# A change to a kernel

A Trainium2 kernel in raw Bass. Each change is traced through the code before it is run; then its result is given, and at the end why.

## The inputs

From the reference program:

~~~python
kernel_name = 'mk_gnn_preln_d4_gnn_r8_6a350a'
~~~

The reference program's inputs, by name, type and shape:

~~~text
x: float32 [6250, 128]
src: int32 [100000]
dst: int32 [100000]
L0_gnn_W1: float32 [3, 128, 128]
L0_gnn_b1: float32 [3, 128]
L0_gnn_W2: float32 [3, 128, 128]
L0_gnn_b2: float32 [3, 128]
L0_gnn_g: float32 [3, 2, 128]
L0_gnn_be: float32 [3, 2, 128]
L0_gnn_rm: float32 [3, 2, 128]
L0_gnn_rv: float32 [3, 2, 128]
L1_gnn_W_msg: float32 [128, 128]
L1_gnn_b_msg: float32 [128]
L1_gnn_W_att: float32 [256, 1]
L1_gnn_b_att: float32 [1]
L1_gnn_W_ih: float32 [384, 128]
L1_gnn_b_ih: float32 [384]
L1_gnn_W_hh: float32 [384, 128]
L1_gnn_b_hh: float32 [384]
L1_gnn_gamma: float32 [128]
L1_gnn_beta: float32 [128]
L2_gnn_enc_w1: float32 [128, 128]
L2_gnn_enc_b1: float32 [128]
L2_gnn_enc_w2: float32 [128, 128]
L2_gnn_enc_b2: float32 [128]
L2_gnn_conv_w: float32 [5, 128, 128]
L2_gnn_gru_wih: float32 [384, 128]
L2_gnn_gru_whh: float32 [384, 128]
L2_gnn_gru_bih: float32 [384]
L2_gnn_gru_bhh: float32 [384]
L2_gnn_dec_w1: float32 [128, 128]
L2_gnn_dec_b1: float32 [128]
L2_gnn_dec_w2: float32 [128, 128]
L2_gnn_dec_b2: float32 [128]
L3_gnn_W: float32 [128, 128]
L3_gnn_b: float32 [128]
~~~

## The kernel

This version passes the check below. Parts that the changes do not touch are left out, as marked.

~~~python
# ... lines 1 to 4 stand in the diff
F32 = mybir.dt.float32
BF16 = mybir.dt.bfloat16
U8 = mybir.dt.uint8
U16 = mybir.dt.uint16
I16 = mybir.dt.int16
F16 = mybir.dt.float16
F32R = mybir.dt.float32r
I32 = mybir.dt.int32
# ... lines 13 to 15 left out
N = 6250
E = 100000
D = 128
P = 128
NB = -(-N // P)
NP = NB * P
SLAB_BLOCKS = 7
NSLAB = NB // SLAB_BLOCKS
SLAB = SLAB_BLOCKS * P
CW = 448
NCH = NP // CW
SLOTS = 7
LN_EPS = 1e-5
HIGH_BITS = -(1 << 12)
assert NB % SLAB_BLOCKS == 0 and NP % CW == 0 and NCH % 2 == 0 and SLAB == 2 * CW and NB % SLOTS == 0
PARTS = [(0, 4), (4, 3)]
PAIR = 2 * P
NCHUNK = (NB + 1) // 2
ROW = NCHUNK * PAIR
HALF_CHUNKS = [(0, 13), (13, 12)]
HALF_COLS = [3200, 3072]
HALF_BYTES = 13 * PAIR
LEAD = [P, 0]
MM_CHUNKS = [[(128, 384), (512, 512), (1024, 512), (1536, 512), (2048, 512), (2560, 512), (3072, 256)],
             [(512 * c, 512) for c in range(6)]]
WIDENERS = [[("scalar", 0, 3), ("vector", 3, 2), ("vector", 5, 2)],
# ... lines 42 to 47 stand in the diff
PAD_KEY = 0x28000000
MAGIC = float(3 << 22)
EDGE_P, EDGE_L = 125, 800
LOG_FREE = 10
FREE = 1 << LOG_FREE
NKEYS = P * FREE
NBUCKET = NB * NCHUNK
BG = -(-NBUCKET // P)
TILE = 256
SLOT_KEYS = P + 1
RUN = 8
# ... lines 59 to 62 left out
GROUP = 8
TROWS = 112
TCH = 7
NT = TROWS * TCH
NG = NT // GROUP
GW = GROUP * P
# ... lines 69 to 71 left out
PLANES = 3
# ... lines 73 to 77 left out
def stage(nc, *names, credited=()):
# ... lines 79 to 90 left out
def scratch(nc, ctx, name, shape, dt=F32):
    return ctx.enter_context(nc.sbuf_tensor(f"{name}_{nc.next_id()}", shape, dt))
class Count:
    def __init__(self, engine, sem):
        self.engine, self.sem, self.n = engine, sem, 0
    def up(self):
        self.n += 1
        return 1
class Sorter:
    def __init__(self, ch):
        self.ch, self.e = ch, ch.engine
# ... lines 102 to 105 left out
    def stage(self, source, target, bit, c0=0, c1=FREE):
        (a, b), (lo, hi) = (self.halves(t[:, c0:c1], bit) for t in (source, target))
        self.e.tensor_tensor(lo, a, b, ALU.min).then_inc(self.ch.sem, self.ch.up())
        self.e.tensor_tensor(hi, a, b, ALU.max).then_inc(self.ch.sem, self.ch.up())
    def turn(self, source, target, bit, c0=0, c1=FREE, falls=True):
# ... lines 111 to 120 left out
def sort_edges(nc, net, src, dst, many, hot, loads):
    ps = net.ps
    matrices, vectors, directs, x = loads
# ... lines 124 to 128 left out
    with ExitStack() as tmp, stage(nc, *names) as (block, s):
        def sb(name, shape, dt=F32):
            return scratch(nc, tmp, name, shape, dt)
# ... lines 132 to 134 left out
        high = sb("e_high", [EDGE_P, 2, EDGE_L], I32)
        low = sb("e_low", [EDGE_P, 2, EDGE_L])
        field = sb("field", [EDGE_P, EDGE_L], I32)
        A = [sb(f"lines{b}", [P, FREE]) for b in (0, 1)]
        B = [sb(f"columns{b}", [P, FREE]) for b in (0, 1)]
# ... lines 140 to 330 left out
        def _(e):
            for n, ends in enumerate((src, dst)):
                v = ends.rearrange("(p l) -> p l", l=EDGE_L)
                for p0, p1 in ((0, 112), (112, EDGE_P)):
                    e.dma_start(edges[p0:p1, n, :], v[p0:p1, :]).then_inc(s["edges"], 16)
            e.wait_ge(s["dve"], sorted_at[0])
            e.dma_start(keys_dram.rearrange("(p l) -> p l", l=FREE), A[1][:, :]).then_inc(s["kout"], 16)
            e.wait_ge(s["kout"], 16)
# ... lines 339 to 404 left out
def fill_counts(nc, net, count, hot):
    ps = net.ps
    row_of, codes_by, orders_by, marks_by = hot
    PER = 8
# ... lines 409 to 411 left out
        apart = [scratch(nc, tmp, f"apart{u}", [P, P // RUN, NCHUNK * RUN], I16) for u in (0, 1)]
        right = [scratch(nc, tmp, f"right{u}", [P, P // RUN, NCHUNK, RUN], BF16) for u in (0, 1)]
        rows = [scratch(nc, tmp, f"count_rows{u}", [P, NCHUNK * P], U16) for u in (0, 1)]
# ... lines 415 to 425 left out
                e.tensor_tensor(apart[u][:, :, :], marks_by[:, :, :], of_block(codes_by, k, RUN), ALU.bitwise_xor).then_inc(s["apart"], 1)
# ... lines 427 to 454 left out
        def _(e):
            for k in range(NB):
                e.wait_ge(s["out"], groups * (k + 1))
                e.dma_start(count[k * P:(k + 1) * P, :], rows[k % 2][:, :].bitcast(U8)).then_inc(s[f"stored{k % 2}"], 16)
            e.wait_ge(s["stored0"], 16 * (NB - NB // 2))
            e.wait_ge(s["stored1"], 16 * (NB // 2))
def count_anything(nc, net, src, dst, count, more):
    ps = net.ps
# ... lines 463 to 466 left out
        def sb(name, shape, dt):
            return scratch(nc, ctx, name, shape, dt)
        ends = sb("ends", [TROWS, 2, TCH * P], I32)
        near = sb("g_near", [TROWS, 2, TCH * P], F32)
        high = sb("g_high", [TROWS, 2, TCH * P], I32)
# ... lines 472 to 477 left out
        rows = [sb(f"rows{b}", [P, GW], F32) for b in (0, 1)]
# ... lines 479 to 481 left out
        where = sb("where", [P, GROUP], I32)
# ... lines 483 to 498 left out
            def _(e):
                load_ends(e, 1, dst)
            @block.gpsimd
            def _(e):
                e.iota(order_i[:, :, :], pattern=[[P, GROUP], [-1, GW]], base=0, channel_multiplier=1)\
                    .then_inc(s["ord"], 1)
                e.iota(dump_i[:, :], pattern=[[P, GROUP]], base=NP << SRC_SHIFT, channel_multiplier=1)\
                    .then_inc(s["ord"], 1)
# ... lines 507 to 553 left out
            def _(e):
                e.wait_ge(s["keys"], 1)
                for c in range(TCH):
                    if c >= 2:
                        e.wait_ge(s["dve"], before_copies[0] + c - 1)
                    e.transpose(ps[:, c % 2, 0:TROWS], place[:, 0, c * P:(c + 1) * P].bitcast(F32),
                                net.ident[0:TROWS, 0:TROWS]).then_inc(s["tr"], 1)
# ... lines 561 to 616 left out
    with ExitStack() as ctx:
        width = HALF_BYTES
        wide = scratch(nc, ctx, "g_wide", [P, width])
        whole_i = scratch(nc, ctx, "whole_i", [P, width], I32)
        digit = scratch(nc, ctx, "digit", [P, width], I32)
        cut = [scratch(nc, ctx, f"cut{p}", [P, width], U8) for p in range(PLANES)]
        with nc.Fori(0, NB) as k:
            for half in (0, 1):
                n, lead = HALF_COLS[half], LEAD[half]
                size = n + lead
                with stage(nc, "dve", "load", "cut", "stored") as (block, s):
                    @block.sync
                    def _(e):
                        e.dma_start(wide[:, lead:size], table[bass.ds(k * P, P), half * HALF_COLS[0]:half * HALF_COLS[0] + n])\
                            .then_inc(s["load"], 16)
                        e.wait_ge(s["cut"], 1)
                        for p in range(PLANES):
                            to = count[bass.ds(k * P, P), half * HALF_BYTES:half * HALF_BYTES + size] if p == 0 else \
                                more[bass.ds(k * P + (p - 1) * NP, P), half * HALF_BYTES:half * HALF_BYTES + size]
                            e.dma_start(to, cut[p][:, 0:size]).then_inc(s["stored"], 16)
                        e.wait_ge(s["stored"], PLANES * 16)
                    @block.vector
                    def _(e):
                        ch = Count(e, s["dve"])
                        if lead:
                            e.memset(wide[:, 0:lead], 0.0).then_inc(ch.sem, ch.up())
                        e.wait_ge(s["load"], 16)
                        e.wait_ge(ch.sem, ch.n) if lead else None
                        e.tensor_copy(whole_i[:, 0:size], wide[:, 0:size]).then_inc(ch.sem, ch.up()); e.wait_ge(ch.sem, ch.n)
                        for p in range(PLANES):
                            e.tensor_scalar(digit[:, 0:size], whole_i[:, 0:size], 8 * p, 255, ALU.logical_shift_right,
                                            ALU.bitwise_and).then_inc(ch.sem, ch.up()); e.wait_ge(ch.sem, ch.n)
                            e.tensor_copy(cut[p][:, 0:size].rearrange("p (t f u) -> p t u f", u=2, f=P),
# ... lines 650 to 656 stand in the diff
        row_of, code_of = sb("row_of", [P, BG * P], BF16), sb("code_of", [P, BG * P], I16)
        orders_by = sb("orders_by", [P, P, NCHUNK], BF16)
        marks_by = sb("marks_by", [P, P // RUN, NCHUNK * RUN], I16)
        sort_edges(nc, net, src, dst, many,
                   (row_of, code_of, sb("order", [P, P], BF16), sb("codes", [P, P], I16), orders_by, marks_by), loads)
        codes_by = sb("codes_by", [P, NBUCKET * RUN], I16)
        def spread(e, done):
            e.copy(codes_by[:, :].rearrange("p (b q) -> p b q", q=RUN),
                   code_of[:, 0:NBUCKET].rearrange("p (b a) -> p b a", a=1).to_broadcast([P, NBUCKET, RUN])).then_inc(done, 1)
# ... lines 666 to 675 stand in the diff
        sb = self.sb
        self.hT = sb("hT", [P, NP])
        self.xN = sb("xN", [P, NP])
        self.ident = sb("ident", [P, P])
        self.zero = sb("zero", [P, 512], BF16)
# ... lines 681 to 694 stand in the diff
    def rsqrt(ch, y, var, root, t):
        e = ch.engine
        e.reciprocal(y, root).then_inc(ch.sem, ch.up()); e.wait_ge(ch.sem, ch.n)
        e.tensor_tensor(t, y, y, ALU.mult).then_inc(ch.sem, ch.up()); e.wait_ge(ch.sem, ch.n)
        e.scalar_tensor_tensor(t, var, LN_EPS, t, ALU.add, ALU.mult).then_inc(ch.sem, ch.up()); e.wait_ge(ch.sem, ch.n)
        e.tensor_scalar(t, t, -0.5, 1.5, ALU.mult, ALU.add).then_inc(ch.sem, ch.up()); e.wait_ge(ch.sem, ch.n)
        e.tensor_tensor(y, y, t, ALU.mult).then_inc(ch.sem, ch.up()); e.wait_ge(ch.sem, ch.n)
    def norm(self, add, before=None):
        nc, ps = self.nc, self.ps
        names = ["passed", "dve", "stats", "root", "before"] + pairs("cut", "normed")
        credited = pairs(*["turned", "added"] * add, "turned_h", "stored")
        with ExitStack() as tmp, stage(nc, *names, credited=credited) as (block, s):
# ... lines 707 to 711 left out
            root = scratch(nc, tmp, "root", [P, NB])
            inv = scratch(nc, tmp, "inv", [P, NB])
            tmp1 = scratch(nc, tmp, "tmp1", [P, NB])
            def cols(i, u):
                b0, nb = PARTS[u]
                return bass.ds(i * SLAB + b0 * P, nb * P)
            @block.tensor
            def _(e):
                if add:
                    with e.Fori(0, NSLAB) as i:
                        for u, (_, nb) in enumerate(PARTS):
# ... lines 723 to 726 left out
                            for b in range(nb):
                                ins = e.transpose(ps[:, u, b * P:(b + 1) * P], self.part[u][:, b * P:(b + 1) * P],
# ... lines 729 to 807 left out
        nc, ps = self.nc, self.ps
        with stage(nc, "passed", "dve", *pairs("cut"), credited=pairs("made", "taken")) as (block, s):
            def cols(i, u):
                b0, nb = PARTS[u]
                return bass.ds(i * SLAB + b0 * P, nb * P)
            @block.scalar
            def _(e):
                with e.Fori(0, NSLAB) as i:
                    for u in (0, 1):
                        e.wait_ge(s[f"made{u}"], i + 1)
                        e.sem_inc(s["passed"])
                        e.copy(self.part[u][:, :], self.hT[:, cols(i, u)]).then_inc(s[f"cut{u}"], 1)
# ... lines 820 to 854 left out
    def stream_counts(self, e, s, plane=0):
        table, row = self.count_rows(plane)
# ... lines 857 to 869 left out
    def aggregate(self, w=None, add_self=False, load=(), prepare_act=None, prepare_dve=None):
        self.sum_over(0, w, add_self, load, prepare_act, prepare_dve)
        self.other_planes(self.sum_over)
    def sum_over(self, plane, w=None, add_self=False, load=(), prepare_act=None, prepare_dve=None):
        nc, ps = self.nc, self.ps
        turns = NB // SLOTS
        first = plane == 0
# ... lines 877 to 882 left out
        with ExitStack() as tmp, stage(nc, *names, credited=credited) as (block, s):
# ... lines 884 to 887 left out
            def cols(i, u):
                b0, nb = PARTS[u]
                return bass.ds(i * SLAB + b0 * P, nb * P)
# ... lines 891 to 1023 left out
            def _(e):
# ... lines 1025 to 1028 left out
                def turn(t, kk, next_slab, half):
# ... lines 1030 to 1042 left out
                if prepare_act is not None:
                    e.wait_ge(s["small"], 16 * len(load))
                    prepare_act(e, s["root"])
            @block.vector
            def _(e):
                def turn(t, kk, next_slab, half):
                    for j in range(SLOTS):
                        if first and isinstance(t, int) or next_slab:
                            for u, (b0, _) in enumerate(PARTS):
                                if j == b0:
                                    e.wait_ge(s[f"kept{u}"], kk + 1 + 1)
                                    e.sem_inc(s["passed"])
                        e.tensor_scalar(high[:, j, :], node_block(kk, j).bitcast(I32), HIGH_BITS, None,
                                        ALU.bitwise_and).then_inc(s[f"high{j}"], 1)
                        widen(e, "vector", t, j, half)
                run(e, turn, end=lambda half: take(e, half, shares[1]))
                if prepare_dve is not None:
# ... lines 1060 to 1069 stand in the diff
        credited = pairs(*[f"mm{n}_" for n in range(L)], *[f"act{n}_" for n in range(1, L + 1)])
        with stage(nc, "passed", "act", *pairs("act0_"), credited=credited) as (block, s):
            mid = [[self.room(2 * n + u) for u in (0, 1)] for n in range(L)]
            def cols(i, u):
                return bass.ds(i * (2 * CW) + u * CW, CW)
            @block.tensor
            def _(e):
                with e.Fori(0, NCH // 2) as i:
# ... lines 1078 to 1112 left out
        nc, ps = self.nc, self.ps
        with stage(nc, "passed", "dve", "act", *pairs("mm", "rz", "new"), credited=pairs("pre", "next")) as (block, s):
            r, z, pre, new = [[self.room(2 * n + u) for u in (0, 1)] for n in range(4)]
            def cols(i, u):
                return bass.ds(i * (2 * CW) + u * CW, CW)
# ... lines 1118 to 1180 left out
        nc, ps = self.nc, self.ps
        with stage(nc, "passed", *pairs("mm"), credited=pairs("out")) as (block, s):
            def cols(i, u):
                return bass.ds(i * (2 * CW) + u * CW, CW)
            @block.tensor
            def _(e):
                with e.Fori(0, NCH // 2) as i:
                    for u in (0, 1):
                        e.wait_ge(s[f"out{u}"], i + 1)
                        e.sem_inc(s["passed"])
                        e.matmul(ps[:, u, 0:CW], w_rep, self.hT[:, cols(i, u)], start=True, stop=True)\
                            .then_inc(s[f"mm{u}"], 1)
            @block.vector
            def _(e):
                with e.Fori(0, NCH // 2) as i:
                    for u in (0, 1):
                        e.wait_ge(s[f"mm{u}"], i + 1)
                        e.sem_inc(s["passed"])
                        e.tensor_copy(scores[:, cols(i, u)], ps[:, u, 0:CW]).then_inc(s[f"out{u}"], 1)
    def attend(self, msg, scores, source_scores, gate_room, plane=0):
        nc, ps = self.nc, self.ps
# ... lines 1202 to 1211 left out
            def _(e):
                self.stream_counts(e, s, plane)
# ... lines 1214 to 1297 left out
            def sb(n, shape):
                return scratch(nc, tmp, n, shape)
            stats, mv = sb("bn_st", [P, parts, 6]), sb("bn_mv", [P, 2])
            root, inv, t, scale, shift = (sb(f"bn_{n}", [P, 1]) for n in ("root", "inv", "t", "scale", "shift"))
# ... lines 1302 to 1318 left out
            def _(e):
                e.wait_ge(s["stats"], parts + 1)
                e.activation(root[:, :], mv[:, 1:2], ACT.Sqrt, bias=self.eps[:, 0:1]).then_inc(s["root"], 1)
                e.wait_ge(s["inv"], 1)
                with e.Fori(0, NSLAB) as i:
                    e.activation(self.hT[:, bass.ds(i * SLAB, SLAB)], self.hT[:, bass.ds(i * SLAB, SLAB)], ACT.Identity,
                                 scale=scale[:, 0:1], bias=shift[:, 0:1]).then_inc(s["done"], 1)
                e.wait_ge(s["done"], NSLAB)
    def finish(self, out):
        nc, ps = self.nc, self.ps
        with stage(nc, "passed", "store", *pairs("cut"), credited=pairs("turned", "added")) as (block, s):
            def cols(i, u):
                b0, nb = PARTS[u]
                return bass.ds(i * SLAB + b0 * P, nb * P)
            @block.scalar
            def _(e):
                with e.Fori(0, NSLAB) as i:
                    for u in (0, 1):
                        e.wait_ge(s[f"turned{u}"], i + 1)
                        e.sem_inc(s["passed"])
                        e.copy(self.part[u][:, :], self.hT[:, cols(i, u)]).then_inc(s[f"cut{u}"], 1)
            @block.tensor
            def _(e):
                with e.Fori(0, NSLAB) as i:
                    for u, (_, nb) in enumerate(PARTS):
# ... lines 1344 to 1347 left out
                        for b in range(nb):
                            ins = e.transpose(ps[:, u, b * P:(b + 1) * P], self.part[u][:, b * P:(b + 1) * P],
# ... lines 1350 to 1352 left out
            def _(e):
                with e.Fori(0, NSLAB) as i:
                    for u, (b0, nb) in enumerate(PARTS):
                        e.wait_ge(s[f"turned{u}"], i + 2)
                        e.sem_inc(s["passed"])
                        e.tensor_tensor(self.xN[:, cols(i, u)], ps[:, u, 0:nb * P], self.xN[:, cols(i, u)], ALU.add)\
                            .then_inc(s[f"added{u}"], 1)
            @block.sync
            def _(e):
# ... lines 1362 to 1364 left out
                for i in range(NSLAB):
                    c0, c1 = i * SLAB, (i + 1) * SLAB
                    e.wait_ge(s["added0"], i + 2)
                    e.wait_ge(s["added1"], i + 2)
                    for p0, p1 in ((0, 112), (112, FULL_P)):
                        e.dma_start(whole[p0:p1, c0:c1], self.xN[p0:p1, c0:c1]).then_inc(s["store"], 16)
                        stores += 1
                    if c0 < FULL_K * P:
                        c1 = min(c1, FULL_K * P)
# ... lines 1374 to 1379 stand in the diff
    with ExitStack() as ctx:
        net = Net(nc, ctx)
        sb = net.sb
        many = sb("many", [P, 1], I32)
        def gates(m):
            return [m[g * D:(g + 1) * D, :] for g in range(3)]
        names, matrices = {}, []
        for key, blocks in (("1ih", gates(a["L1_gnn_W_ih"])), ("1hh", gates(a["L1_gnn_W_hh"])),
# ... lines 1388 to 1396 left out
        b1i, b1h, b1s = sb("b1i", [P, 3]), sb("b1h", [P, 3]), sb("b1s", [P, 3])
        b2i, b2h, b2s = sb("b2i", [P, 3]), sb("b2h", [P, 3]), sb("b2s", [P, 3])
        gam, bet, e1, e2, d1, d2, b3 = (sb(n, [P, 1]) for n in ("gam", "bet", "e1", "e2", "d1", "d2", "b3"))
        w_att = sb("w_att", [P, 2])
        b_att = sb("b_att", [P, 1])
        b_msg = sb("b_msg", [P, D])
        w_msg = sb("w_msg", [P, D + 1])
        att_rep = sb("att_rep", [P, P])
        vectors = [(b1i[:, :], three(a["L1_gnn_b_ih"])), (b1h[:, :], three(a["L1_gnn_b_hh"])),
                   (b2i[:, :], three(a["L2_gnn_gru_bih"])), (b2h[:, :], three(a["L2_gnn_gru_bhh"])),
                   (gam[:, :], column(a["L1_gnn_gamma"])), (bet[:, :], column(a["L1_gnn_beta"])),
                   (e1[:, :], column(a["L2_gnn_enc_b1"])), (e2[:, :], column(a["L2_gnn_enc_b2"])),
                   (d1[:, :], column(a["L2_gnn_dec_b1"])), (d2[:, :], column(a["L2_gnn_dec_b2"])),
                   (b3[:, :], column(a["L3_gnn_b"])),
                   (w_msg[:, D:D + 1], a["L1_gnn_W_att"][0:D, :]),
                   (w_att[:, :], a["L1_gnn_W_att"].rearrange("(g p) o -> p (g o)", p=P)),
# ... lines 1413 to 1483 stand in the diff
    nc = bacc.Bacc("TRN2", target_bir_lowering=False, num_devices=1)
    arrays, aps = {}, {}
    for name, value in inputs.items():
        value = np.ascontiguousarray(value)
        arrays[f"in_{name}"] = value
        aps[name] = nc.dram_tensor(f"in_{name}", value.shape, mybir.dt.from_np(value.dtype), kind="ExternalInput").ap()
    out = nc.dram_tensor("out", (N, D), F32, kind="ExternalOutput").ap()
# ... lines 1491 to 1493 left out
~~~

## The check

Each version is built for the chip and then run in the instruction-level simulator with its race detector on. The run must end, and the outputs must be finite and agree with the reference within bounds. A version can fail by a data race, a semaphore race, a deadlock, NaN or inf, wrong values, a read of memory that it has not written, or a refusal by the build. The simulator fills memory that was never written with NaN and refuses most reads of bytes that still belong to an earlier tile. The race detector takes semaphore waits and drains, with what follows from them, as order. Queue order serves between TensorE's matmuls and transposes, except in the row-tile case below; on another engine it does not order a compute instruction's write after an earlier compute instruction's read, whatever the distance. It also counts as data races, when nothing orders them, two engines on one PSUM bank and 32-partition quadrant, reads included; two matmuls from different row tiles of one tiling mode into one bank and quadrant; and two Pool instructions in which different Q7 cores both read or both write the same 16 partitions, the cores being counted from each operand's start partition. A wait on an engine's compute instruction covers its earlier compute instructions. Most reads of SBUF or PSUM bytes last written under another tensor's name are refused, padding included.

## Change 1, to the kernel above

~~~diff
--- before.py
+++ after.py
@@ -1,4 +1,6 @@
+from collections import defaultdict
 from contextlib import ExitStack, contextmanager
+from dataclasses import dataclass
 import numpy as np
 import concourse.bass as bass
 from concourse import mybir
@@ -42,6 +44,20 @@
             [("scalar", 0, 3), ("vector", 3, 2), ("vector", 5, 1)]]
 MOST_BANKS = 7
 FULL_P, FULL_K = divmod(N, NB)
+THIRDS = [(0, 19), (19, 16), (35, 14)]
+THIRD_PAIRS = [(0, 10), (10, 8), (18, 7)]
+SUMS = [[(128, 384), (512, 512), (1024, 512), (1536, 512), (2048, 512)],
+        [(0, 512), (512, 512), (1024, 512), (1536, 512)],
+        [(0, 512), (512, 512), (1024, 512), (1536, 256)]]
+BY_ACT = [1024, 768, 768]
+ROW_BYTES = 10 * PAIR
+ROW_SLOTS = 9
+WIDE_SLOTS = 3
+CUT_SLOTS = 3
+HEAD = 6
+TAKE_AT = 1
+LAG = 4
+EVERY = 4
 def first_column(half):
     return half * HALF_COLS[0] - LEAD[half]
 KEY_BASE = 0x20000000
@@ -650,7 +666,7 @@
                                           digit[:, 0:size].rearrange("p (t u f) -> p t u f", u=2, f=P))\
                                 .then_inc(ch.sem, ch.up()); e.wait_ge(ch.sem, ch.n)
                         e.sem_inc(s["cut"])
-def build_counts(nc, net, src, dst, count, more, many, loads, meanwhile):
+def build_counts(nc, net, src, dst, count, many, loads, meanwhile):
     with ExitStack() as ctx:
         def sb(name, shape, dt):
             return scratch(nc, ctx, name, shape, dt)
@@ -666,10 +682,6 @@
             return 1
         meanwhile(spread)
         fill_counts(nc, net, count, (row_of, codes_by, orders_by, marks_by))
-    flag = nc.values_load(many[0:1, 0:1], min_val=0, max_val=1)
-    with nc.If(flag > 0):
-        count_anything(nc, net, src, dst, count, more)
-    return flag
 class Net:
     def __init__(self, nc, ctx):
         self.nc, self.ctx = nc, ctx
@@ -681,14 +693,22 @@
         self.eps = sb("eps", [P, 1])
         self.part = [sb(f"part{u}", [P, nb * P]) for u, (_, nb) in enumerate(PARTS)]
         self.ps = ctx.enter_context(nc.psum_tensor("ps", [P, 8, 512], F32))
-    def use_counts(self, count, more, many):
-        sb = self.sb
-        self.count, self.more, self.many = count, more, many
-        self.aggT = sb("aggT", [P, NP])
-        self.hN = sb("hN", [P, NP + HALF_BYTES])
-        self.ring = sb("ring", [P, SLOTS, HALF_BYTES], U8)
+    def use_counts(self, ctx, count, more):
+        self.count, self.more = count, more
+        self.aggT = scratch(self.nc, ctx, "aggT", [P, NP])
+        self.hN = scratch(self.nc, ctx, "hN", [P, 2 * NP])
+        self.ring = scratch(self.nc, ctx, "ring", [P, SLOTS, HALF_BYTES], U8)
     def sb(self, name, shape, dt=F32):
         return self.ctx.enter_context(self.nc.sbuf_tensor(name, shape, dt))
+    def reload(self, x):
+        with stage(self.nc, "x") as (block, s):
+            @block.sync
+            def _(e):
+                e.dma_start(self.xN[0:112, :], x[0:112 * NB, :].rearrange("(p k) f -> p (k f)", k=NB)).then_inc(s["x"], 16)
+                e.dma_start(self.xN[112:FULL_P, :], x[112 * NB:FULL_P * NB, :].rearrange("(p k) f -> p (k f)", k=NB)).then_inc(s["x"], 16)
+                e.dma_start(self.xN[FULL_P:P, 0:FULL_K * P], x[FULL_P * NB:N, :].rearrange("(a k) f -> a (k f)", a=1))\
+                    .then_inc(s["x"], 16)
+                e.wait_ge(s["x"], 48)
     def room(self, n):
         return self.hN[:, n * CW:(n + 1) * CW]
     @staticmethod
@@ -1060,10 +1080,8 @@
                     e.wait_ge(s["root"], 1)
                     prepare_dve(Count(e, s["dve"]))
     def other_planes(self, body):
-        nc = self.nc
-        with nc.If(self.many > 0):
-            for plane in range(1, PLANES):
-                body(plane)
+        for plane in range(1, PLANES):
+            body(plane)
     def dense(self, source, layers, target, first_relu=False):
         nc, ps = self.nc, self.ps
         L = len(layers)
@@ -1374,6 +1392,290 @@
                         e.dma_start(rest[:, c0:c1], self.xN[FULL_P:P, c0:c1]).then_inc(s["store"], 16)
                         stores += 1
                 e.wait_ge(s["store"], 16 * stores)
+@dataclass(frozen=True)
+class Gru:
+    w_in: list
+    w_state: list
+    b_in: list
+    b_state: list
+    b_sum: list
+@dataclass(frozen=True)
+class Chunk:
+    first: int
+    blocks: int
+    layer: int
+    third: int
+    at: int
+    turn: int
+    lane: int
+    apart: int
+    product: int
+    made: int
+    @property
+    def cols(self):
+        return slice(self.first * P, (self.first + self.blocks) * P)
+    @property
+    def size(self):
+        return self.blocks * P
+class Flow:
+    def __init__(self, net, layers, weights=None, add_self=False):
+        self.net, self.layers, self.weights, self.add_self = net, layers, weights, add_self
+        self.gated = isinstance(layers[0], Gru)
+        self.total = 3 * len(layers) * NB
+        self.head, self.chunks = [], []
+        self.need = [[0] * NB for _ in layers]
+        made = 0
+        for q in range(3):
+            for b, n in self.chunk_blocks(q):
+                made += 1
+                self.head.append(Chunk(b, n, -1, -1, b - HEAD, -1, 0, 0, b - HEAD, made))
+        for n in range(len(layers)):
+            for q in range(3):
+                third = 3 * n + q
+                base, tail = (third + 1) * NB, third + 1 == 3 * len(layers)
+                for j, (b, nb) in enumerate(self.chunk_blocks(q)):
+                    at = base + (TAKE_AT + 1 + 2 * j if tail else 1 + EVERY * j)
+                    made += n + 1 < len(layers)
+                    self.chunks.append(Chunk(b, nb, n, third, at, len(self.chunks) + 1, j % 2 if tail else 0, int(tail and j > 0),
+                                             at + LAG if n + 1 < len(layers) else -HEAD - 1, made))
+        self.starting, self.turning = defaultdict(list), defaultdict(list)
+        for c in self.chunks:
+            self.starting[c.at].append(c)
+        for c in self.head + self.chunks:
+            self.turning[c.product].append(c)
+            if c.layer + 1 < len(layers):
+                for b in range(c.first, c.first + c.blocks):
+                    self.need[c.layer + 1][b] = c.made
+        self.steps = range(-HEAD, self.chunks[-1].at + LAG + WIDE_SLOTS + 1)
+    @staticmethod
+    def chunk_blocks(q):
+        b0, n = THIRDS[q]
+        return [(0, 1)] * (q == 0) + [(b, 2) for b in range(b0 + (q == 0), b0 + n, 2)]
+    @staticmethod
+    def where(g):
+        return g // (3 * NB), g // NB % 3, g % NB
+    def takes(self, third):
+        n = len(SUMS[third % 3])
+        return (range(n), range(0)) if self.add_self else (range(0, n, 2), range(1, n, 2))
+    def taken(self, third, upto):
+        done = [sum(len(self.takes(t)[i]) for t in range(third)) for i in (0, 1)]
+        return [done[i] + sum(c < upto for c in self.takes(third)[i]) for i in (0, 1)]
+    def run(self):
+        net, nc, ps = self.net, self.net.nc, self.net.ps
+        total, gated, layers, add_self = self.total, self.gated, self.layers, self.add_self
+        L = 0 if gated else len(layers[0])
+        last_third = 3 * len(layers)
+        SOURCE = 7
+        names = [f"row{j}" for j in range(ROW_SLOTS)] + [
+            "high", "hi", "lo", "wide_act", "wide_dve", "used", "summed", "took_dve", "took_act", "product", "kept",
+            "first", "second", "mid", "gates", "rz", "pre", "new", "next", "dve"]
+        with ExitStack() as tmp, stage(nc, *names) as (block, s):
+            wide = scratch(nc, tmp, "wide", [P, WIDE_SLOTS, ROW_BYTES], F32R)
+            high = scratch(nc, tmp, "high", [P, CUT_SLOTS, P], I32)
+            hi = scratch(nc, tmp, "hi", [P, CUT_SLOTS, P], F32R)
+            lo = scratch(nc, tmp, "lo", [P, CUT_SLOTS, P], F32R)
+            room = [[scratch(nc, tmp, f"room{i}{u}", [P, PAIR]) for u in (0, 1)] for i in range(3 if gated else 1)]
+            rows = net.ring[:, :, :].rearrange("p j f -> p (j f)")[:, 0:ROW_SLOTS * ROW_BYTES].rearrange("p (j f) -> p j f", f=ROW_BYTES)
+            def source(layer, k, n=1):
+                c = layer % 2 * NP + k * P
+                return net.hN[:, c:c + n * P]
+            def sums_at(q, c):
+                w0, size = SUMS[q][c]
+                o = THIRDS[q][0] * P + w0 - (P if q == 0 else 0)
+                return slice(o, o + size)
+            def widen(copy, g, c0, c1):
+                _, q, _ = self.where(g)
+                return copy(wide[:, g % WIDE_SLOTS, c0:c1].rearrange("p (t u f) -> p t u f", u=2, f=P),
+                            rows[:, g % ROW_SLOTS, c0:c1].rearrange("p (t f u) -> p t u f", u=2, f=P))
+            @block.sync
+            def _(e):
+                for g in range(total):
+                    _, q, k = self.where(g)
+                    if g >= ROW_SLOTS:
+                        e.wait_ge(s["wide_act"], g - ROW_SLOTS + 1)
+                        e.wait_ge(s["wide_dve"], g - ROW_SLOTS + 1)
+                    t0, nt = THIRD_PAIRS[q]
+                    e.dma_start(rows[:, g % ROW_SLOTS, 0:nt * PAIR], net.count[k * P:(k + 1) * P, t0 * PAIR:(t0 + nt) * PAIR])\
+                        .then_inc(s[f"row{g % ROW_SLOTS}"], 16)
+                e.wait_ge(s["wide_act"], total)
+                e.wait_ge(s["wide_dve"], total)
+            @block.gpsimd
+            def _(e):
+                for g in range(total):
+                    n, q, k = self.where(g)
+                    e.wait_ge(s["high"], g + 1)
+                    if g >= CUT_SLOTS:
+                        e.wait_ge(s["used"], g - CUT_SLOTS + 1)
+                    e.tensor_tensor(lo[:, g % CUT_SLOTS, :], source(n, k), high[:, g % CUT_SLOTS, :].bitcast(F32), ALU.subtract)\
+                        .then_inc(s["lo"], 1)
+            @block.tensor
+            def _(e):
+                for g in self.steps:
+                    if 0 <= g < total:
+                        n, q, k = self.where(g)
+                        e.wait_ge(s["hi"], g + 1)
+                        e.wait_ge(s["lo"], g + 1)
+                        e.wait_ge(s["wide_act"], g + 1)
+                        early = True
+                        for c, (w0, size) in enumerate(SUMS[q]):
+                            if early and w0 + size > BY_ACT[q]:
+                                e.wait_ge(s["wide_dve"], g + 1)
+                                early = False
+                            if k == 0 and g:
+                                dve, act = self.taken(g // NB - 1, c + 1)
+                                e.wait_ge(s["took_dve"], dve)
+                                if act:
+                                    e.wait_ge(s["took_act"], act)
+                            for part in (hi, lo):
+                                ins = e.matmul(ps[:, c, 0:size], part[:, g % CUT_SLOTS, :], wide[:, g % WIDE_SLOTS, w0:w0 + size],
+                                               start=k == 0 and part is hi, stop=k == NB - 1 and part is lo,
+                                               skip_group_check=True)
+                            if k == NB - 1 and c + 1 < len(SUMS[q]):
+                                ins.then_inc(s["summed"], 1)
+                        ins.then_inc(s["used"], 1)
+                    for c in self.starting[g]:
+                        dve, act = self.taken(c.third, MOST_BANKS)
+                        e.wait_ge(s["took_dve"], dve)
+                        if act:
+                            e.wait_ge(s["took_act"], act)
+                        bank = 0 if c.lane else 5
+                        if gated:
+                            gru = layers[c.layer]
+                            if c.turn > 1 + c.apart:
+                                e.wait_ge(s["rz"], 2 * (c.turn - 1 - c.apart))
+                                e.wait_ge(s["pre"], c.turn - 1 - c.apart)
+                            for g_ in (0, 1):
+                                o = ps[:, bank, g_ * PAIR:g_ * PAIR + c.size]
+                                e.matmul(o, gru.w_in[g_], net.aggT[:, c.cols], start=True, stop=False)
+                                e.matmul(o, gru.w_state[g_], net.hT[:, c.cols], start=False, stop=True)
+                            e.matmul(ps[:, bank + 1, PAIR:PAIR + c.size], gru.w_state[2], net.hT[:, c.cols], start=True, stop=True)
+                            e.matmul(ps[:, bank + 1, 0:c.size], gru.w_in[2], net.aggT[:, c.cols], start=True, stop=True)\
+                                .then_inc(s["gates"], 1)
+                        else:
+                            if c.turn > 1 + c.apart:
+                                e.wait_ge(s["mid" if L > 1 else "next"], c.turn - 1 - c.apart)
+                            e.matmul(ps[:, bank, 0:c.size], layers[c.layer][0][0], net.aggT[:, c.cols], start=True, stop=True)\
+                                .then_inc(s["first"], 1)
+                    for c in self.starting[g - 1] if L > 1 else ():
+                        e.wait_ge(s["mid"], c.turn)
+                        if c.turn > 1 + c.apart:
+                            e.wait_ge(s["next"], c.turn - 1 - c.apart)
+                        e.matmul(ps[:, 1 if c.lane else 6, 0:c.size], layers[c.layer][1][0], room[0][c.turn % 2][:, 0:c.size],
+                                 start=True, stop=True).then_inc(s["second"], 1)
+                    for c in self.turning[g]:
+                        if c.turn > 0:
+                            e.wait_ge(s["next"], c.turn)
+                        if c.made > 1:
+                            e.wait_ge(s["kept"], c.made - 1)
+                        for b in range(c.blocks):
+                            o = ps[:, SOURCE, b * P:(b + 1) * P]
+                            piece = net.hT[:, (c.first + b) * P:(c.first + b + 1) * P]
+                            if self.weights is None:
+                                ins = e.transpose(o, piece, net.ident[:, :])
+                            else:
+                                ins = e.matmul(o, piece, self.weights[c.layer + 1], start=True, stop=True)
+                        ins.then_inc(s["product"], 1)
+            def take(e, third, mine, name):
+                q = third % 3
+                before = sum(len(SUMS[t % 3]) - 1 for t in range(third))
+                for c in mine:
+                    if c + 1 < len(SUMS[q]):
+                        e.wait_ge(s["summed"], before + c + 1)
+                    else:
+                        e.wait_ge(s["used"], (third + 1) * NB)
+                    o, size = sums_at(q, c), SUMS[q][c][1]
+                    if add_self:
+                        ins = e.tensor_tensor(net.aggT[:, o], ps[:, c, 0:size], net.hT[:, o], ALU.add)
+                    elif name == "took_act":
+                        ins = e.copy(net.aggT[:, o], ps[:, c, 0:size])
+                    else:
+                        ins = e.tensor_copy(net.aggT[:, o], ps[:, c, 0:size])
+                    ins.then_inc(s[name], 1)
+            @block.scalar
+            def _(e):
+                for g in self.steps:
+                    if 0 <= g < total:
+                        n, q, k = self.where(g)
+                        e.wait_ge(s["high"], g + 1)
+                        if g >= CUT_SLOTS:
+                            e.wait_ge(s["used"], g - CUT_SLOTS + 1)
+                        e.copy(hi[:, g % CUT_SLOTS, :], high[:, g % CUT_SLOTS, :].bitcast(F32)).then_inc(s["hi"], 1)
+                        e.wait_ge(s[f"row{g % ROW_SLOTS}"], g // ROW_SLOTS * 16 + 16)
+                        if g >= WIDE_SLOTS:
+                            e.wait_ge(s["used"], g - WIDE_SLOTS + 1)
+                        widen(e.copy, g, 0, BY_ACT[q]).then_inc(s["wide_act"], 1)
+                    if g >= NB and g % NB == TAKE_AT and g // NB <= last_third:
+                        take(e, g // NB - 1, self.takes(g // NB - 1)[1], "took_act")
+                    behind = g - WIDE_SLOTS
+                    for c in self.starting[behind]:
+                        bank, u = 0 if c.lane else 5, c.turn % 2
+                        if gated:
+                            e.wait_ge(s["gates"], c.turn)
+                            if c.turn > 2:
+                                e.wait_ge(s["next"], c.turn - 2)
+                            for i in (0, 1):
+                                e.activation(room[i][u][:, 0:c.size], ps[:, bank, i * PAIR:i * PAIR + c.size], ACT.Sigmoid,
+                                             bias=layers[c.layer].b_sum[i]).then_inc(s["rz"], 1)
+                        else:
+                            _, func, scale, bias = layers[c.layer][0]
+                            e.wait_ge(s["first"], c.turn)
+                            if L > 1 and c.turn > 2:
+                                e.wait_ge(s["second"], c.turn - 2)
+                            out = room[0][u][:, 0:c.size] if L > 1 else net.hT[:, c.cols]
+                            e.activation(out, ps[:, bank, 0:c.size], func, scale=scale, bias=bias)\
+                                .then_inc(s["mid" if L > 1 else "next"], 1)
+                    for c in self.starting[behind - 1]:
+                        u = c.turn % 2
+                        if gated:
+                            e.wait_ge(s["pre"], c.turn)
+                            e.activation(room[2][u][:, 0:c.size], room[2][u][:, 0:c.size], ACT.Tanh, bias=layers[c.layer].b_in[2])\
+                                .then_inc(s["new"], 1)
+                        elif L > 1:
+                            _, func, scale, bias = layers[c.layer][1]
+                            e.wait_ge(s["second"], c.turn)
+                            e.activation(net.hT[:, c.cols], ps[:, 1 if c.lane else 6, 0:c.size], func, scale=scale, bias=bias)\
+                                .then_inc(s["next"], 1)
+                    for c in self.turning[behind]:
+                        e.wait_ge(s["product"], c.made)
+                        e.copy(source(c.layer + 1, c.first, c.blocks), ps[:, SOURCE, 0:c.size]).then_inc(s["kept"], 1)
+                e.wait_ge(s["next"], self.chunks[-1].turn)
+            @block.vector
+            def _(e):
+                ch = Count(e, s["dve"])
+                for g in self.steps:
+                    if 0 <= g < total:
+                        n, q, k = self.where(g)
+                        if q == 0:
+                            e.wait_ge(s["kept"], self.need[n][k])
+                        if g >= CUT_SLOTS:
+                            e.wait_ge(s["hi"], g - CUT_SLOTS + 1)
+                            e.wait_ge(s["lo"], g - CUT_SLOTS + 1)
+                        e.tensor_scalar(high[:, g % CUT_SLOTS, :], source(n, k).bitcast(I32), HIGH_BITS, None, ALU.bitwise_and)\
+                            .then_inc(s["high"], 1)
+                        e.wait_ge(s[f"row{g % ROW_SLOTS}"], g // ROW_SLOTS * 16 + 16)
+                        if g >= WIDE_SLOTS:
+                            e.wait_ge(s["used"], g - WIDE_SLOTS + 1)
+                        widen(e.tensor_copy, g, BY_ACT[q], THIRD_PAIRS[q][1] * PAIR).then_inc(s["wide_dve"], 1)
+                    if g >= NB and g % NB == TAKE_AT and g // NB <= last_third:
+                        take(e, g // NB - 1, self.takes(g // NB - 1)[0], "took_dve")
+                    if gated:
+                        for c in self.starting[g - WIDE_SLOTS]:
+                            bank, u = 0 if c.lane else 5, c.turn % 2
+                            r, pre = room[0][u][:, 0:c.size], room[2][u][:, 0:c.size]
+                            e.wait_ge(s["rz"], 2 * c.turn)
+                            e.scalar_tensor_tensor(pre, ps[:, bank + 1, PAIR:PAIR + c.size], layers[c.layer].b_state[2], r,
+                                                   ALU.add, ALU.mult).then_inc(ch.sem, ch.up())
+                            e.wait_ge(ch.sem, ch.n)
+                            e.tensor_tensor(pre, ps[:, bank + 1, 0:c.size], pre, ALU.add).then_inc(s["pre"], 1)
+                        for c in self.starting[g - WIDE_SLOTS - 2]:
+                            u = c.turn % 2
+                            z, new, h = room[1][u][:, 0:c.size], room[2][u][:, 0:c.size], net.hT[:, c.cols]
+                            e.wait_ge(s["new"], c.turn)
+                            e.tensor_tensor(h, h, new, ALU.subtract).then_inc(ch.sem, ch.up()); e.wait_ge(ch.sem, ch.n)
+                            e.tensor_tensor(h, h, z, ALU.mult).then_inc(ch.sem, ch.up()); e.wait_ge(ch.sem, ch.n)
+                            e.tensor_tensor(h, h, new, ALU.add).then_inc(s["next"], 1)
+                if gated:
+                    e.wait_ge(s["next"], self.chunks[-1].turn)
 def program(nc, a, out):
     count = nc.dram_tensor("count", [NP, ROW], U8, kind="Internal").ap()
     more = nc.dram_tensor("more", [(PLANES - 1) * NP, ROW], U8, kind="Internal").ap()
@@ -1413,71 +1715,98 @@
                    (b_att[:, :], a["L1_gnn_b_att"].rearrange("(a o) -> a o", a=1).to_broadcast([P, 1]))]
         directs = [(b_msg[:, :], a["L1_gnn_b_msg"].rearrange("(a f) -> a f", a=1).to_broadcast([P, D])),
                    (w_msg[:, 0:D], a["L1_gnn_W_msg"])]
+        layers0, steps = 3, 5
+        w12 = sb("w12", [P, layers0, 2, D])
+        vec = sb("vec", [P, 5, 2 * layers0])
+        bn = sb("bn", [P, 4, 2 * layers0])
+        w_steps = sb("w_steps", [P, steps, D])
+        def by_layer(tile):
+            return tile.rearrange("p (l n) -> p l n", n=2)
+        for n, v in enumerate((a["L0_gnn_b1"], a["L0_gnn_b2"])):
+            vectors += [(by_layer(vec[:, 0, :])[:, :, n], v.rearrange("l f -> f l"))]
+        for q, v in enumerate((a["L0_gnn_g"], a["L0_gnn_be"], a["L0_gnn_rm"], a["L0_gnn_rv"])):
+            vectors += [(vec[:, 1 + q, :], v.rearrange("l n f -> f (l n)"))]
+        for n, m in enumerate((a["L0_gnn_W1"], a["L0_gnn_W2"])):
+            directs += [(w12[:, :, n, :], m.rearrange("l i o -> i l o"))]
+        directs += [(w_steps[:, :, :], a["L2_gnn_conv_w"].rearrange("l i o -> i l o"))]
+        def norm_factors(ch, vec, bn):
+            e = ch.engine
+            net.rsqrt(ch, bn[:, 1, :], vec[:, 4, :], bn[:, 0, :], bn[:, 2, :])
+            e.tensor_tensor(bn[:, 1, :], bn[:, 1, :], vec[:, 1, :], ALU.mult).then_inc(ch.sem, ch.up()); e.wait_ge(ch.sem, ch.n)
+            e.tensor_tensor(bn[:, 3, :], vec[:, 0, :], vec[:, 3, :], ALU.subtract).then_inc(ch.sem, ch.up()); e.wait_ge(ch.sem, ch.n)
+            e.tensor_tensor(bn[:, 3, :], bn[:, 3, :], bn[:, 1, :], ALU.mult).then_inc(ch.sem, ch.up()); e.wait_ge(ch.sem, ch.n)
+            e.tensor_tensor(bn[:, 3, :], bn[:, 3, :], vec[:, 2, :], ALU.add).then_inc(ch.sem, ch.up()); e.wait_ge(ch.sem, ch.n)
         def wt(key):
             return [net.wT[:, i, :] for i in names[key]]
         net.wT = sb("wT", [P, len(matrices), P])
         def before_counts(spread):
-            with stage(nc, "one") as (block, s):
+            with stage(nc, "one", "root", "dve") as (block, s):
                 @block.vector
                 def _(e):
                     e.tensor_tensor(b1s[:, :], b1i[:, :], b1h[:, :], ALU.add).then_inc(s["one"], 1)
                     e.tensor_tensor(b2s[:, :], b2i[:, :], b2h[:, :], ALU.add).then_inc(s["one"], 1)
                     e.tensor_copy(att_rep[:, :], w_att[:, 1:2].to_broadcast([P, P])).then_inc(s["one"], 1)
                     e.wait_ge(s["one"], 3)
+                    ch = Count(e, s["dve"])
+                    e.wait_ge(s["root"], 1)
+                    norm_factors(ch, vec, bn)
+                @block.scalar
+                def _(e):
+                    e.activation(bn[:, 0, :], vec[:, 4, :], ACT.Sqrt, bias=net.eps[:, 0:1]).then_inc(s["root"], 1)
             net.norm(add=False, before=spread)
-        net.use_counts(count, more, build_counts(nc, net, a["src"], a["dst"], count, more, many[:, :],
-                                                 (matrices, vectors, directs, a["x"]), before_counts))
-        w12 = sb("w12", [P, 2, D])
-        vec = sb("vec", [P, 5, 2])
-        bn = sb("bn", [P, 4, 2])
-        layers0 = 3
-        with nc.Fori(0, layers0) as layer:
-            load = [(w12[:, n, :], m.rearrange("l i o -> (l i) o")[bass.ds(layer * D, D), :])
-                    for n, m in enumerate((a["L0_gnn_W1"], a["L0_gnn_W2"]))]
-            load += [(vec[:, 0, n:n + 1], v.rearrange("l (f o) -> (l f) o", o=1)[bass.ds(layer * D, D), :])
-                     for n, v in enumerate((a["L0_gnn_b1"], a["L0_gnn_b2"]))]
-            load += [(vec[:, 1 + q, n:n + 1],
-                      v.rearrange("l n (f o) -> (l n f) o", o=1)[bass.ds(layer * (2 * D) + n * D, D), :])
-                     for q, v in enumerate((a["L0_gnn_g"], a["L0_gnn_be"], a["L0_gnn_rm"], a["L0_gnn_rv"]))
-                     for n in (0, 1)]
-            def norm_roots(e, done):
-                e.activation(bn[:, 0, :], vec[:, 4, :], ACT.Sqrt, bias=net.eps[:, 0:1]).then_inc(done, 1)
-            def norm_factors(ch):
-                e = ch.engine
-                net.rsqrt(ch, bn[:, 1, :], vec[:, 4, :], bn[:, 0, :], bn[:, 2, :])
-                e.tensor_tensor(bn[:, 1, :], bn[:, 1, :], vec[:, 1, :], ALU.mult).then_inc(ch.sem, ch.up()); e.wait_ge(ch.sem, ch.n)
-                e.tensor_tensor(bn[:, 3, :], vec[:, 0, :], vec[:, 3, :], ALU.subtract).then_inc(ch.sem, ch.up()); e.wait_ge(ch.sem, ch.n)
-                e.tensor_tensor(bn[:, 3, :], bn[:, 3, :], bn[:, 1, :], ALU.mult).then_inc(ch.sem, ch.up()); e.wait_ge(ch.sem, ch.n)
-                e.tensor_tensor(bn[:, 3, :], bn[:, 3, :], vec[:, 2, :], ALU.add).then_inc(ch.sem, ch.up()); e.wait_ge(ch.sem, ch.n)
-            net.aggregate(add_self=True, load=load, prepare_act=norm_roots, prepare_dve=norm_factors)
-            net.dense(net.aggT, [(w12[:, n, :], ACT.Relu, bn[:, 1, n:n + 1], bn[:, 3, n:n + 1]) for n in (0, 1)], net.hT)
-        net.norm(add=True)
+        build_counts(nc, net, a["src"], a["dst"], count, many[:, :], (matrices, vectors, directs, a["x"]), before_counts)
         source_scores = sb("source_scores", [P, NB])
-        scores = net.hN[:, 0:NP]
-        gate_room = net.hN[:, NP:NP + HALF_BYTES]
-        with nc.sbuf_tensor("msg", [P, NP], F32) as msg:
-            net.messages(msg, w_msg[:, :], b_msg[:, :], b_att[:, 0:1], source_scores)
-            net.target_scores(att_rep[:, :], scores)
-            net.attend(msg, scores, source_scores, gate_room)
-            net.other_planes(lambda plane: net.attend(msg, scores, source_scores, gate_room, plane))
-        net.gru(wt("1ih"), wt("1hh"), [b1i[:, g:g + 1] for g in range(3)], [b1h[:, g:g + 1] for g in range(3)],
-                [b1s[:, g:g + 1] for g in range(3)])
-        net.batch_norm(gam[:, :], bet[:, :])
-        net.norm(add=True)
-        net.dense(net.hT, [(wt("2e1")[0], ACT.Relu, 1.0, e1[:, :]), (wt("2e2")[0], ACT.Identity, 1.0, e2[:, :])], net.hT)
-        w_step = sb("w_step", [P, D])
-        steps = 5
-        with nc.Fori(0, steps) as step:
-            net.aggregate(w_step[:, :], load=[(w_step[:, :], a["L2_gnn_conv_w"].rearrange("l i o -> (l i) o")
-                                               [bass.ds(step * D, D), :])])
-            net.gru(wt("2ih"), wt("2hh"), [b2i[:, g:g + 1] for g in range(3)], [b2h[:, g:g + 1] for g in range(3)],
-                    [b2s[:, g:g + 1] for g in range(3)])
-        net.dense(net.hT, [(wt("2d1")[0], ACT.Relu, 1.0, d1[:, :]), (wt("2d2")[0], ACT.Sigmoid, 1.0, d2[:, :])], net.hT,
-                  first_relu=True)
-        net.norm(add=True)
-        net.aggregate()
-        net.dense(net.aggT, [(wt("3")[0], ACT.Identity, 1.0, b3[:, :])], net.hT)
-        net.finish(out)
+        def gru_biases(b_in, b_state, b_sum):
+            return [[b[:, g:g + 1] for g in range(3)] for b in (b_in, b_state, b_sum)]
+        def gated_layer():
+            scores = net.hN[:, 0:NP]
+            gate_room = net.hN[:, NP:NP + HALF_BYTES]
+            net.norm(add=True)
+            with nc.sbuf_tensor(f"msg_{nc.next_id()}", [P, NP], F32) as msg:
+                net.messages(msg, w_msg[:, :], b_msg[:, :], b_att[:, 0:1], source_scores)
+                net.target_scores(att_rep[:, :], scores)
+                net.attend(msg, scores, source_scores, gate_room)
+                if net.many_planes:
+                    net.other_planes(lambda plane: net.attend(msg, scores, source_scores, gate_room, plane))
+            net.gru(wt("1ih"), wt("1hh"), *gru_biases(b1i, b1h, b1s))
+            net.batch_norm(gam[:, :], bet[:, :])
+            net.norm(add=True)
+            net.dense(net.hT, [(wt("2e1")[0], ACT.Relu, 1.0, e1[:, :]), (wt("2e2")[0], ACT.Identity, 1.0, e2[:, :])], net.hT)
+        def decode():
+            net.dense(net.hT, [(wt("2d1")[0], ACT.Relu, 1.0, d1[:, :]), (wt("2d2")[0], ACT.Sigmoid, 1.0, d2[:, :])], net.hT,
+                      first_relu=True)
+            net.norm(add=True)
+        def layer_scales(n):
+            return [(w12[:, n, m, :], ACT.Relu, bn[:, 1, 2 * n + m:2 * n + m + 1], bn[:, 3, 2 * n + m:2 * n + m + 1]) for m in (0, 1)]
+        with ExitStack() as room:
+            net.use_counts(room, count, more)
+            net.many_planes = False
+            Flow(net, [layer_scales(n) for n in range(layers0)], add_self=True).run()
+            gated_layer()
+            Flow(net, [Gru(wt("2ih"), wt("2hh"), *gru_biases(b2i, b2h, b2s))] * steps,
+                 weights=[w_steps[:, n, :] for n in range(steps)]).run()
+            decode()
+            Flow(net, [[(wt("3")[0], ACT.Identity, 1.0, b3[:, :])]]).run()
+            net.finish(out)
+        flag = nc.values_load(many[0:1, 0:1], min_val=0, max_val=1)
+        with nc.If(flag > 0):
+            count_anything(nc, net, a["src"], a["dst"], count, more)
+            net.reload(a["x"])
+            net.norm(add=False)
+            with ExitStack() as room:
+                net.use_counts(room, count, more)
+                net.many_planes = True
+                for n in range(layers0):
+                    net.aggregate(add_self=True)
+                    net.dense(net.aggT, layer_scales(n), net.hT)
+                gated_layer()
+                for n in range(steps):
+                    net.aggregate(w_steps[:, n, :])
+                    net.gru(wt("2ih"), wt("2hh"), *gru_biases(b2i, b2h, b2s))
+                decode()
+                net.aggregate()
+                net.dense(net.aggT, [(wt("3")[0], ACT.Identity, 1.0, b3[:, :])], net.hT)
+                net.finish(out)
 def kernel(**inputs):
     import concourse.bacc as bacc
     from concourse.bass_utils import run_bass_kernel_spmd
~~~

### Trace

1. The diff, hunk by hunk.
- Imports: `defaultdict`, `dataclass`.
- Constants: `THIRDS`, `THIRD_PAIRS`, `SUMS`, `BY_ACT`, slot counts, `HEAD = 6`, `LAG = 4`, `WIDE_SLOTS = 3`.
- `build_counts`: loses `more`, the flag and the `nc.If`.
- `use_counts`: takes a context; `hN` becomes `[P, 2 * NP]`, while `aggT` and `ring` become scratch.
- `reload`: three DMAs into `xN`.
- `other_planes`: loses its `nc.If`.
- `Gru`, `Chunk`, `Flow`: a new pipeline over `wide`, `high`, `hi`, `lo`, `room`, `ring`, `hN`, `aggT`, `hT`; PSUM banks 0-4 (sums), 5/6 or 0/1 (layers), 7 (products); 29 semaphores.
- `program`: weights load up front, `norm_factors` moves into `before_counts`, `Flow` runs on the common path, and the old path sits under one `nc.If`.

2. Do the thirds tile the count row? `ROW` is 25*256 = 6400, which is a 128-column lead plus 49*128. Pairs 0-9 hold the lead and blocks 0-18, 10-17 hold blocks 19-34, 18-24 hold 35-48. `SUMS` widths are 384+4*512 = 2432 = 19*128, 2048 = 16*128 and 1792 = 14*128. Nine row slots of 2560 bytes take 23040 of the ring's 7*3328 = 23296. The geometry closes.

3. Space during the gated `Flow`, in bytes per partition.
- `Net`: 25088*2 + 512 + 1024 + 4 + 3584 = 55300.
- `hN` 50176, `aggT` 25088, `ring` 23296: 98560.
- `wide` 30720, the three cut buffers 4608, six rooms 6144: 41472.
- `wT`: the named keys suggest 17 matrices, 8704.
- `w12` 3072, `w_steps` 2560, `vec` 120, `bn` 96, `att_rep` 512, `b_msg` 512, `w_msg` 516, `source_scores` 196, small vectors about 116: 7700.

The sum is 211736. The Trainium skill's SBUF page gives about 208 KiB usable, which is 212992. It fits by about 1.2 KiB, before small padding. The scratch of `attend` is left out, so its sum beside the larger `hN` cannot be formed.

4. Slot rings. `high` is rewritten after `hi` and `lo` reach `g - 2`. `hi`, `lo` and `wide` are rewritten after `used` reaches `g - 2`. At g=3 that is one used step, namely step 0, whose slot is being replaced. Rows are refilled at g=9 after both widen counts reach 1. Each `row{j}` semaphore has only one DMA in flight, because the widen copies waited for the earlier one. These close.

5. Do PSUM banks collide? At k=0 of a new third, PE waits `took_dve` and `took_act` through bank c before writing it. Layer banks wait `rz` and `pre`, or `mid` and `next`, of the bank's previous chunk. Tail chunks in banks 0/1 first wait for every take of their third. Bank 7 is rewritten after `e.wait_ge(s["kept"], c.made - 1)`. All close.

6. Head products. `self.head` gets products at `b - HEAD`: block 0 at -6, blocks 1-2 at -5, blocks 3-4 at -3, and so on to 41. `made` runs 1 to 25 (10+8+7). PE transposes chunk 1 at step -6 and raises `product` to 1. At step -5, chunk 2 must pass `e.wait_ge(s["kept"], 1)`. `kept` is raised only by the scalar engine, in `for c in self.turning[behind]`. With `behind = g - WIDE_SLOTS`, chunk 1 is copied at scalar step -3. The question is what the scalar engine does before that.

7. Scalar steps -6, -5 and -4 have `behind` = -9, -8 and -7. Is anything filed under those keys? The last layer's chunks are built with `at + LAG if n + 1 < len(layers) else -HEAD - 1`, so their `product` is -7. That value is meant to lie outside the steps: PE starts at -6 and never looks up -7. Filing is nevertheless unconditional: `for c in self.head + self.chunks:` followed by `self.turning[c.product].append(c)`. Only the update of `need` sits under the layer test. So `turning[-7]` holds all 25 last-layer chunks.

8. The scalar engine at step g=-4. `0 <= g < total` is false, the take is skipped, and `starting[-7]` and `starting[-8]` are empty because every `at` of a chunk in `self.chunks` is at least 50. Then `for c in self.turning[behind]` looks up key -7. Its first instruction is `e.wait_ge(s["product"], c.made)`. In the first flow, with three layers, `made` is 25 after the head, 50 after layer 0 and 75 after layer 1. The last layer adds nothing, since `made += n + 1 < len(layers)` adds False. The wait is therefore for `product >= 75`.

9. Can `product` reach 75? PE has raised it to 1 at step -6. At step -5 it waits for `kept >= 1`. The scalar engine is held at -4, before the -3 copy that would give `kept` 1. The scalar engine's program is one in-order stream, so the later copy cannot pass the wait. PE likewise stays on its wait. Could another engine raise either? `product` is raised only in PE's turning loop and `kept` only in the scalar loop, so no.

10. The other engines join the stall. Vector at g=0 waits `kept >= need[0][0]`, which is 1, so `high` never rises. Pool waits `high >= 1`. Sync issues nine row loads and then waits for `wide_act >= 1`. Scalar and tensor wait on each other forever.

11. Does a guard remove the entry? `turning` is a plain `defaultdict(list)`, nothing deletes a key, and the scalar loop tests neither layer nor `c.product`. The range begins at `-HEAD`, so -7 + 3 = -4 lies inside it. The one-layer flow has the same fault with a threshold of 25. The suspicion is confirmed.

12. Remaining places, briefly.
- `hN` halves alternate by layer, and `need` waits order their reads.
- `aggT` rewrites follow `used` and `summed`, which cover PE's earlier reads.
- The lag between chunk stages gives no further cycle: a chunk at `at` gets its gated `next` at vector step at+5, needing only `used >= at + 3`, and PE's wait at at+4 comes after that matmul.
- `norm_factors` reads `vec`, loaded in left-out lines beside `b1i`, which the same stage already reads.
- The fallback branch needs the flag, which is read after the first flow.

13. Weighing. Unseen scratch in `attend` leaves some chance of a refusal for space. The cycle in steps 7 to 9 is certain on every schedule and sits at the start of the first `Flow`, before any layer result exists. The forecast is a deadlock: the scalar engine waits for `product >= 75` while the tensor engine waits for `kept >= 1`.

Verdict before the run: it deadlocks (chance of passing: 3 in 100).

### Result

The version deadlocked.

~~~text
DeadlockException: Deadlock detected!
simulate(): machine quiescent with 38 timeline(s) still parked — deadlock:
  core 0 I-13019: parked on SemWait { wait: SyncWait { sync_type: semaphore, id: 118, ant_name: Some("product_4026"), wait_mode: sem_ge_imm, wait_value: Some(75), wait_reg: None }, receive_overhead_ns: 8 }
  core 0 I-16235: parked on SemWait { wait: SyncWait { sync_type: semaphore, id: 119, ant_name: Some("kept_4027"), wait_mode: sem_ge_imm, wait_value: Some(1), wait_reg: None }, receive_overhead_ns: 7 }
[cut]
~~~

## Trying a fix

Steps 7 to 9 found it: the scalar engine's `product_4026 >= 75` is the last-layer chunks' wait under key -7, and the tensor engine's `kept_4027 >= 1` is its counterpart. Filing must skip chunks without a next layer, so that no engine's lag can reach them.

~~~diff
--- before.py
+++ after.py
@@ -1443,6 +1443,6 @@
             self.starting[c.at].append(c)
         for c in self.head + self.chunks:
-            self.turning[c.product].append(c)
             if c.layer + 1 < len(layers):
+                self.turning[c.product].append(c)
                 for b in range(c.first, c.first + c.blocks):
                     self.need[c.layer + 1][b] = c.made
~~~

Head chunks have layer -1 and stay filed, as do all chunks before the last layer, so products and copies now match one to one and scalar step -3 raises `kept` to 1. No space or count changes. The gated lag, bank and slot waits recount without a cycle. The remaining risk is a race or wrong value further on that the early stall hid, since no `Flow` step past the head has run. Chance of passing: 85 in 100.

The patched version passed the check.

The run confirms that filing only chunks with a next layer removes the stall and that the common-path flows run to their end; the patched version was not run on a chip. The check's values bear on these flows only where the flag stays down, since under a raised flag `net.finish(out)` in the branch writes the output again. The patch cures the fault: it adds no wait and gives up no overlap or part of the change. The expression `else -HEAD - 1` is still computed but files nothing, so it could be simplified. The flagged branch is tested only if the inputs raise the flag.

## Why change 1 failed

The rule comes from the code: a wait may be placed only where the increments it counts can happen without the waiting engine's later instructions. The printed lines of the kernel before the change show no step table shared by engines with different lags; many of its loops are left out. A chip would hang as well (not run); the Trainium skill's page "Debugging Trainium Hangs" lists an unsatisfiable set of semaphore waits as a cause.

The trace in hindsight. The forecast before the change was run was right, and steps 7 to 9 decided it. Step 3's 17 matrices are inferred from key names whose list is partly left out, and its `attend` total could not be formed. The first result settles that the build accepted the kernel, since simulation began. That run stopped in the first flow. The patched version passed, which bears out step 12 for the later flows; on the flagged branch it bears only as far as the check's inputs reach.

To carry over. When a software pipeline files work under a sentinel step meant as "never", check every engine's lookup with its own lag: a key outside one engine's range can lie inside another's.
